# A change to a kernel

A Trainium2 kernel in raw Bass. Each change is traced through the code before it is run; then its result is given, and at the end why.

## The inputs

The reference program's inputs, by name, type and shape:

~~~text
L0_attn_x: float32 [1, 4096, 256]
L0_attn_rms_w: float32 [256]
L0_attn_W_in: float32 [256, 1024]
L0_attn_conv_w: float32 [512, 1, 4]
L0_attn_conv_b: float32 [512]
L0_attn_W_x: float32 [512, 544]
L0_attn_W_dt: float32 [512, 512]
L0_attn_A_log: float32 [512, 16]
L0_attn_W_out: float32 [512, 256]
L0_ffn_w1: float32 [8, 256, 704]
L0_ffn_w3: float32 [8, 256, 704]
L0_ffn_w2: float32 [8, 704, 256]
~~~

## The kernel

This version passes the check below. Parts that the changes do not touch are left out, as marked.

~~~python
import concourse.bass as bass
from concourse import mybir
from contextlib import ExitStack
f32 = mybir.dt.float32
bf16 = mybir.dt.bfloat16
ALU = mybir.AluOpType
ACT = mybir.ActivationFunctionType
def mamba_moe_layer(nc, x, rms_w, W_in, conv_w, conv_b, W_x, W_dt, A_log, W_out, w1, w3, w2, out):
    T, D = x.shape[1], x.shape[2]
    DI, N = A_log.shape
    TAPS = conv_w.shape[2]
    E, _, FF = w1.shape
    P = 128
    TC = T // E
    NT = TC // P
    KD = D // P
    ND = DI // P
    HALO = TAPS - 1
    NG = 2
    GPD = N // NG
    Q = ND * GPD
    NS = Q * NG
    RING = 4
    LAG = 3
    SG = 4
    FT = FF // P
    FR = FF - FT * P
    W = 2 * N
    assert FR * 2 == P and Q % RING == 0 and TC == 512 and 3 * W <= P
    EPS = 1e-5
    ctx = ExitStack()
    with ctx:
        def sb(name, shape, dt=f32):
            return ctx.enter_context(nc.sbuf_tensor(name, shape, dt))
        def pb(name):
            return ctx.enter_context(nc.psum_tensor(name, [P, TC], f32))
        def sem(name):
            return ctx.enter_context(nc.semaphore(name))
        b_all = sb("b_all", [P, N, TC])
        c_all = sb("c_all", [P, N, TC])
        ring = sb("ring", [P, RING, NG, TC])
        dt_ = sb("dt_", [P, ND, TC])
        xs = sb("xs", [P, ND, TC])
# ... lines 44 to 48 left out
        xpre = sb("xpre", [P, ND, HALO + TC])
# ... lines 50 to 52 left out
        xn2 = sb("xn2", [P, NT, D])
        bc_r = sb("bc_r", [3 * W, TC])
        bc_s = sb("bc_s", [3 * W, TC], bf16)
        win = sb("win", [P, KD, 2 * DI])
        wc = sb("wc", [P, ND, DI])
        wbc = sb("wbc", [P, ND, 3, W])
        wout = sb("wout", [P, ND, D])
        cdiag = sb("cdiag", [P, ND, TAPS, P])
        w13 = sb("w13", [P, KD, 2, FT * P])
        w13t = sb("w13t", [P, KD, P])
        w2s = sb("w2s", [P, FT + 1, D])
        ident = sb("ident", [P, P])
        pick = sb("pick", [3 * W, W], bf16)
        a_neg = sb("a_neg", [P, ND, N])
        cw = sb("cw", [P, ND, TAPS])
        cb = sb("cb", [P, ND])
# ... lines 69 to 86 left out
        NB = len(gbank)
        def spread_uses(*ss):
            return [("SP", SG * s + k) for s in ss for k in range(SG)]
        def uses(name, *ks):
            return [(name, k) for k in ks]
        USES = (uses("XT", *range(KD)) + spread_uses(4, 5) + uses("IN", 0, 1) + spread_uses(6) + uses("IN", 2, 3)
                + uses("M", 0, 1) + spread_uses(7) + uses("CV", 0) + uses("RES", 0, 1) + uses("CV", 1) + uses("RES", 2, 3)
                + uses("CV", 2, 3) + uses("OXT", *range(KD)) + uses("BC", 0) + uses("GATE", 0, 1) + uses("DT", 0)
                + uses("GATE", 2, 3) + uses("DT", 1) + uses("GATE", 4) + uses("TAIL", 0) + uses("DT", 2) + uses("UP", 0)
                + uses("DT", 3) + uses("UP", 1, 2, 3, 4) + spread_uses(0) + uses("DOWN", 0) + spread_uses(2)
                + uses("DOWN", 1) + spread_uses(1, 3))
        SPREADS = [(0, 0), (0, 1), (1, 0), (1, 1), (0, 2), (0, 3), (1, 2), (1, 3)]
        assert len(USES) % NB == 0
        PER = len(USES) // NB
        POS = {use: p for p, use in enumerate(USES)}
        OF_BACK = ("M", "OXT", "GATE", "TAIL", "UP", "DOWN")
        full = [sem(f"full{b}") for b in range(NB)]
        free = [sem(f"free{b}") for b in range(NB)]
        def known(i):
            return isinstance(i, int)
        def has_front(i):
            return not known(i) or i < E - 1
        def has_scan(i):
            return not known(i) or 0 <= i < E
        def has_back(i):
            return not known(i) or i >= 1
        def has_next(i):
            return not known(i) or i < E - 2
        def of_scan(use):
            return use[0] == "SP" and use[1] >= N
        def there(use, i):
            return has_scan(i) if of_scan(use) else has_back(i) if use[0] in OF_BACK else has_front(i)
        def uses_of(b, i, before=len(USES)):
            return sum(there(USES[p], i) for p in range(b, before, NB))
        lacking = [2 * PER - uses_of(b, -1) - uses_of(b, 0) for b in range(NB)]
        def nth(i, name, k):
            p = POS[name, k]
            b = p % NB
            if known(i):
                return b, lacking[b] + sum(uses_of(b, j) for j in range(-1, i)) + uses_of(b, i, p) + 1
            return b, (i + 1) * PER + p // NB + 1
        def wait_full(e, i, name, k):
            b, n = nth(i, name, k)
            e.wait_ge(full[b], n)
            return gbank[b]
        def wait_read(e, i, name, k):
            b, n = nth(i, name, k)
            e.wait_ge(free[b], n)
        def wait_free(e, i, name, k):
            b, n = nth(i, name, k)
            e.wait_ge(free[b], n - 1)
            return gbank[b]
        def wait_spread(e, c, which, n):
            k = SPREADS.index((which, n // SG)) * SG + n % SG
            wait_read(e, c if k >= N else c - 1, "SP", k)
        def filled(ins, name, k):
            ins.then_inc(full[POS[name, k] % NB], 1)
        def read_out(ins, name, k):
            ins.then_inc(free[POS[name, k] % NB], 1)
        events = []
        class Event:
            def __init__(self, name, number):
                self.sem, self.number = sem("s_" + name), number
                events.append(self)
            def wait(self, e, c, j=None):
                n = (c + 1) * self.number + (self.number if j is None else j)
                if not known(n) or n > self.number:
                    e.wait_ge(self.sem, n)
            def by(self, ins):
                ins.then_inc(self.sem, 1)
        x_in, x1_in, w13_in, w2_in, stored = (Event(n, k) for n, k in (
            ("x_in", 16), ("x1_in", 16), ("w13_in", 64), ("w2_in", 32), ("stored", 16)))
        bn_ok = Event("bn_ok", 1)
        stats = Event("stats", 1)
        scales = Event("scales", 11)
        kept_ok = Event("kept_ok", 2)
        xn_ok = Event("xn_ok", NT)
        halo_ok = Event("halo_ok", 1)
        xs_ok = Event("xs_ok", 2)
        soft = Event("soft", 3 * ND)
        dt_ok = Event("dt_ok", ND)
        bc_ok = Event("bc_ok", 4)
        u_ok = Event("u_ok", ND)
        uk_ok = Event("uk_ok", ND - 2)
        sr_ok = Event("sr_ok", 1)
        bu_ok = Event("bu_ok", Q)
        e_ok = Event("e_ok", NS)
        h_ok = Event("h_ok", NS)
        st_ok = Event("st_ok", Q)
        ch_ok = Event("ch_ok", 2 * Q)
        y_ok = Event("y_ok", Q)
        yg_ok = Event("yg_ok", ND)
        x1a_ok = Event("x1a_ok", NT)
        bn2_ok = Event("bn2_ok", 1)
        stats2 = Event("stats2", 1)
        scales2 = Event("scales2", 4)
        xn2_ok = Event("xn2_ok", NT)
        silu_ok = Event("silu_ok", 3)
        tail_ok = Event("tail_ok", 1)
        s_ld = [sem(f"s_ld{n}") for n in range(4)]
        s_id = sem("s_id")
        s_c = sem("s_c")
        s_ca = sem("s_ca")
        s_tr = sem("s_tr")
        s_tc = sem("s_tc")
        POOL_CONSTS, DVE_CONSTS = 17, KD + ND * TAPS + 3
        block = ctx.enter_context(nc.Block())
        def rows(t, c):
            return t[0, bass.ds(c * TC, TC), :].rearrange("(b p) d -> p b d", p=P)
        def run(e, table, group=None, before=None, always=False):
            def iteration(i):
                on = {"next": (has_next(i), i + 2), "handed": (not known(i) or i < E, i + 1), "front": (has_front(i), i + 1),
                      "scan": (has_scan(i), i), "back": (has_back(i), i - 1)}
                if has_scan(i) and before:
                    before(i)
                for q in range(Q):
                    if group and (always or has_scan(i)):
                        group(i, q)
                    for at, part, job in table:
                        if at == q and on[part][0]:
                            job(on[part][1], i)
            for _, part, job in table:
                if part == "next":
                    job(0, -2)
            iteration(-1)
            iteration(0)
            with e.Fori(1, E - 2) as i:
                iteration(i)
            for i in range(E - 2, E + 1):
                iteration(i)
        @block.sync
        def _(e):
            for ev in events:
                e.sem_inc(ev.sem, ev.number)
            for b in range(NB):
                e.sem_inc(full[b], lacking[b])
                e.sem_inc(free[b], lacking[b])
            def load_x(c):
                e.dma_start(xin[:, :, :], rows(x, c)).then_inc(x_in.sem, 16)
            def load_x1(c):
                e.dma_start(x1[:, :, :], rows(x, c)).then_inc(x1_in.sem, 16)
            def load_w13(c):
                for j, w in enumerate((w1, w3)):
                    src = w[bass.ds(c, 1), :, :].rearrange("a (k p) f -> p (a k) f", p=P)
                    e.dma_start(w13[:, :, j, :], src[:, :, 0:FT * P]).then_inc(w13_in.sem, 16)
                    e.dma_start(w13t[:, :, j * FR:(j + 1) * FR], src[:, :, FT * P:FF]).then_inc(w13_in.sem, 16)
            def load_w2(c):
                e.dma_start(w2s[:, 0:FT, :], w2[bass.ds(c, 1), 0:FT * P, :].rearrange("a (k p) d -> p (a k) d", p=P)).then_inc(w2_in.sem, 16)
                e.dma_start(w2s[P - FR:P, FT:FT + 1, :], w2[bass.ds(c, 1), FT * P:FF, :].rearrange("a p d -> p a d")).then_inc(w2_in.sem, 16)
            load_x(0)
            e.dma_start(cw[:, :, :], conv_w.rearrange("(d p) a k -> p d (a k)", p=P)).then_inc(s_ld[0], 16)
            e.dma_start(cb[:, :], conv_b.rearrange("(d p) -> p d", p=P), allow_slow_non_contiguous=True).then_inc(s_ld[0], 16)
            e.dma_start(rw[:, :], rms_w.rearrange("(d p) -> p d", p=P), allow_slow_non_contiguous=True).then_inc(s_ld[0], 16)
            e.dma_start(a_neg[:, :, :], A_log.rearrange("(d p) n -> p d n", p=P)).then_inc(s_ld[0], 16)
            e.dma_start(wx_ld, W_x.rearrange("(k p) n -> p k n", p=P)).then_inc(s_ld[1], 16)
            e.dma_start(win[:, :, :], W_in.rearrange("(k p) n -> p k n", p=P)).then_inc(s_ld[3], 16)
            e.dma_start(wdt_ld, W_dt.rearrange("(k p) n -> p k n", p=P)).then_inc(s_ld[2], 16)
            e.dma_start(wout[:, :, :], W_out.rearrange("(k p) n -> p k n", p=P)).then_inc(s_ld[3], 16)
            load_x1(0)
            load_w13(0)
            load_w2(0)
            def next_x(i):
                xs_ok.wait(e, i + 1, 1)
                load_x(i + 2)
            def back(i):
                if not known(i) or i < E:
                    wait_full(e, i, "UP", FT - 1)
                    load_w13(i)
                    wait_full(e, i, "DOWN", NT // 2 - 1)
                    load_w2(i)
                wait_read(e, i, "DOWN", NT // 2 - 1)
                e.dma_start(rows(out, i - 1), x1[:, :, :]).then_inc(stored.sem, 16)
                stored.wait(e, i - 1)
                if not known(i) or i < E:
                    load_x1(i)
            next_x(-1)
            next_x(0)
            with e.Fori(1, E - 2) as i:
                next_x(i)
                back(i)
            for i in range(E - 2, E + 1):
                back(i)
        @block.gpsimd
        def _(e):
            made = [0]
            def step(ins):
                made[0] += 1
                ins.then_inc(s_id, 1)
                e.wait_ge(s_id, made[0])
# ... lines 276 to 292 left out
            def hand_on(c, i):
                if not known(c) or c < E:
                    scales.wait(e, c)
                x1a_ok.wait(e, c - 2)
                kept_ok.by(e.tensor_tensor(kept[:, 1, :, :], kept[:, 0, :, :], zeros, ALU.add))
                kept_ok.wait(e, c, 1)
                if not known(c) or c < E:
                    kept_ok.by(e.tensor_tensor(kept[:, 0, :, :], st[:, 9:11, :], zeros, ALU.add))
            def front(c, i):
                j = [0]
                def then(ins):
                    j[0] += 1
                    scales.by(ins)
                    scales.wait(e, c, j[0])
# ... lines 307 to 317 left out
                then(e.tensor_tensor(s, r, r2, ALU.mult))
                then(e.tensor_tensor(nm, m, minus, ALU.mult))
                then(e.tensor_tensor(bs, nm, s, ALU.mult))
                then(e.tensor_tensor(br, nm, r, ALU.mult))
                then(e.tensor_tensor(rp, r, one, ALU.add))
            def group(c, q):
                slot, n = ring[:, q % RING, :, :], q % GPD * NG
                st_ok.wait(e, c, q + 1)
                if q < GPD:
                    for k in range(n, n + NG):
                        wait_spread(e, c, 1, k)
                ch_ok.by(e.tensor_tensor(slot, slot, c_all[:, n:n + NG, :], ALU.mult))
                ch_ok.wait(e, c, 2 * q + 1)
                ch_ok.by(e.tensor_tensor(slot[:, 0, :], slot[:, 0, :], slot[:, 1, :], ALU.add))
            def back(c, i):
                def then(ins, j):
                    scales2.by(ins)
                    scales2.wait(e, c, j)
                stats2.wait(e, c)
                xn2_ok.wait(e, c - 1)
                then(e.tensor_tensor(st2[:, 0, :], mv2[:, :, 1], eps, ALU.add), 1)
                then(e.tensor_tensor(st2[:, 1, :], st2[:, 0, :], mhalf, ALU.pow), 2)
                then(e.tensor_tensor(st2[:, 2, :], mv2[:, :, 0], minus, ALU.mult), 3)
                then(e.tensor_tensor(st2[:, 3, :], st2[:, 2, :], st2[:, 1, :], ALU.mult), 4)
            table = [(8, "back", back), (24, "handed", hand_on), (24, "next", front)]
            run(e, table, group)
        @block.vector
        def _(e):
            e.wait_ge(s_ld[1], 16)
            for r in range(3):
                e.tensor_copy(wbc[:, :, r, :], wx_ld[:, :, DI:DI + W]).then_inc(s_c, 1)
# ... lines 349 to 351 left out
            e.wait_ge(s_ld[0], 64)
            e.wait_ge(s_ld[3], 32)
            for k in range(KD):
                e.tensor_scalar(win[:, k, :], win[:, k, :], rw[:, k:k + 1], None, ALU.mult).then_inc(s_c, 1)
            e.wait_ge(s_id, POOL_CONSTS)
            for d in range(ND):
                for k in range(TAPS):
                    e.tensor_scalar(cdiag[:, d, k, :], ident[:, :], cw[:, d, k:k + 1], None, ALU.mult).then_inc(s_c, 1)
            for k in range(ND):
                e.wait_ge(s_tr, ND + k + 1)
                e.tensor_copy(wc[:, k, :], gbank[k][:, :]).then_inc(s_tc, 1)
            def take():
                e.tensor_copy(taken[:, :], rw[0:1, 0:1])
            def row_stats(c, src, tmp, dst, first, second):
                for b in range(NT):
                    last = e.bn_stats(tmp[:, b, :], src[:, b, :])
                first.by(last)
                first.wait(e, c)
                take()
                for b in range(NT):
                    last = e.bn_aggr(dst[:, b, :], tmp[:, b, :])
                second.by(last)
            def x_stats(c, i):
                x_in.wait(e, c)
                stats.wait(e, c - 1)
                scales.wait(e, c - 1)
                row_stats(c, xin, bn, mv, bn_ok, stats)
            def split_bc(c, i):
                bank = wait_full(e, i, "BC", 0)
                bc_ok.wait(e, c - 1)
                bc_ok.by(e.tensor_copy(bc_s[:, :], bank[0:3 * W, :]))
                bc_ok.wait(e, c, 1)
                read_out(e.tensor_tensor(bc_r[:, :], bank[0:3 * W, :], bc_s[:, :], ALU.subtract), "BC", 0)
                wait_read(e, i, "BC", 0)
                for r in (1, 2):
                    bc_ok.by(e.tensor_copy(bc_s[r * W:(r + 1) * W, :], bc_r[r * W:(r + 1) * W, :]))
                bc_ok.wait(e, c, 3)
                third = slice(2 * W, 3 * W)
                bc_ok.by(e.tensor_tensor(bc_s[third, :], bc_r[third, :], bc_s[third, :], ALU.subtract))
            def dt_of(d):
                def job(c, i):
                    soft.wait(e, c, 3 * (d + 1))
                    dt_ok.by(e.scalar_tensor_tensor(dt_[:, d, :], xpre[:, d, HALO:HALO + TC], 0.0, dt_[:, d, :], ALU.max, ALU.add))
                return job
            def keep_u(c, i):
                dt_ok.wait(e, c)
                u_ok.wait(e, c - 1)
                for d in range(2, ND):
                    uk_ok.by(e.tensor_tensor(u_kept[:, d - 2, :], dt_[:, d, :], xs[:, d, :], ALU.mult))
            def u_of(c, d):
                bu_ok.wait(e, c, d * GPD)
                if d < 2:
                    dt_ok.wait(e, c, d + 1)
                    xs_ok.wait(e, c, 1)
                    u_ok.by(e.tensor_tensor(ubank[:, :], dt_[:, d, :], xs[:, d, :], ALU.mult))
                else:
                    uk_ok.wait(e, c, d - 1)
                    u_ok.by(e.tensor_copy(ubank[:, :], u_kept[:, d - 2, :]))
            def bu(c, q):
                n = q % GPD * NG
                u_ok.wait(e, c, q // GPD + 1)
                y_ok.wait(e, c, q - RING + 1)
                if q < GPD:
                    for k in range(n, n + NG):
                        wait_spread(e, c, 0, k)
                bu_ok.by(e.tensor_tensor(ring[:, q % RING, :, :], b_all[:, n:n + NG, :],
                                         ubank[:, :].unsqueeze(1).broadcast_to([P, NG, TC]), ALU.mult))
            def start(c):
                u_of(c, 0)
                bu(c, 0)
            def group(c, q):
                bu_ok.wait(e, c, q + 1)
                st_ok.wait(e, c - 1, q + 1)
                for n in range(NG):
                    j = q * NG + n
                    e_ok.wait(e, c, j + 1)
                    row = ring[:, q % RING, n, :]
                    h_ok.by(e.tensor_tensor_scan(row, ebank[j % 2][:, :], row, initial=state[:, q, n:n + 1],
                                                 op0=ALU.mult, op1=ALU.add))
                if q + 1 < Q:
                    if (q + 1) % GPD == 0:
                        u_of(c, (q + 1) // GPD)
                    bu(c, q + 1)
                h_ok.wait(e, c, NG * (q + 1))
                st_ok.by(e.tensor_copy(state[:, q, :], ring[:, q % RING, :, TC - 1]))
            def gated(d):
                def job(c, i):
                    y_ok.wait(e, c, GPD * (d + 1))
                    sr_ok.wait(e, c)
                    yg_ok.by(e.tensor_tensor(sres[:, d, :], ybank[:, :], sres[:, d, :], ALU.mult))
                return job
            def add_rows(name, t, ready):
                def job(c, i):
                    bank = wait_full(e, i, name, t)
                    ready.wait(e, c)
                    two = x1[:, 2 * t:2 * t + 2, :]
                    read_out(e.tensor_tensor(two, two, bank[:, :].rearrange("p (b d) -> p b d", b=2), ALU.add), name, t)
                return job
            def x1_stats(c, i):
                for t in range(NT // 2):
                    wait_read(e, i, "M", t)
                stats2.wait(e, c - 1)
                scales2.wait(e, c - 1)
                row_stats(c, x1, bn2, mv2, bn2_ok, stats2)
            def hidden(f):
                def job(c, i):
                    silu_ok.wait(e, c, 2)
                    bank = wait_full(e, i, "UP", f)
                    read_out(e.tensor_tensor(hb[:, f, :], hb[:, f, :], bank[:, :], ALU.mult), "UP", f)
                return job
            def hidden_tail(c, i):
                silu_ok.wait(e, c, 3)
                wait_read(e, i, "TAIL", 0)
                tail_ok.by(e.tensor_tensor(hb[FR:P, FT, :], hb[FR:P, FT, :], up_t[FR:P, :], ALU.mult))
            table = [(2, "back", gated(ND - 1)), (4, "scan", dt_of(ND - 1)), (5, "scan", keep_u),
                     (6, "back", add_rows("M", 0, x1a_ok)), (6, "back", add_rows("M", 1, x1a_ok)), (7, "back", x1_stats),
                     (14, "front", split_bc), (17, "front", dt_of(0)), (19, "front", dt_of(1)), (22, "next", x_stats),
                     (22, "back", hidden_tail), (23, "back", hidden(0)), (24, "back", hidden(1)), (25, "front", dt_of(2)),
                     (25, "back", hidden(2)), (26, "back", hidden(3)), (26, "back", hidden(4)),
                     (28, "back", add_rows("DOWN", 0, xn2_ok)), (30, "back", add_rows("DOWN", 1, xn2_ok))]
            table += [(GPD * (d + 1) + 2, "scan", gated(d)) for d in range(ND - 1)]
            run(e, table, group, before=start)
        @block.scalar
        def _(e):
            LOG_EXP = "natural_log_exp_and_others"
            e.preload_act_table_set(LOG_EXP)
# ... lines 478 to 481 left out
            e.wait_ge(s_ca, 2)
            e.wait_ge(s_c, DVE_CONSTS)
            e.wait_ge(s_id, POOL_CONSTS)
            def group(c, q):
                d = q // GPD
                dt_ok.wait(e, c, d + 1)
                for n in range(NG):
                    j = q * NG + n
                    h_ok.wait(e, c, j - 1)
                    k = q % GPD * NG + n
                    e_ok.by(e.activation(ebank[j % 2][:, :], dt_[:, d, :], ACT.Exp, scale=a_neg[:, d, k:k + 1]))
            def move(name, k, i, dst, bias=None):
                bank = wait_full(e, i, name, k)
                if bias is None:
                    ins = e.activation(dst, bank[:, :], ACT.Copy)
                else:
                    ins = e.activation(dst, bank[:, :], ACT.Identity, bias=bias)
                read_out(ins, name, k)
            def normal(c, i):
                scales.wait(e, c)
                for b in range(NT):
                    xn_ok.by(e.activation(xin[:, b, :], xin[:, b, :], ACT.Identity,
                                          bias=st[:, 8, b:b + 1], scale=st[:, 6, b:b + 1]))
            def turned(name):
                def job(c, i):
                    for k in range(KD):
                        move(name, k, i, xT[:, k, :])
                return job
            def before_conv(*ds):
                def job(c, i):
                    for d in ds:
                        dt_ok.wait(e, c - 1, d + 1)
                        move("IN", d, i, xpre[:, d, HALO:HALO + TC])
                return job
            def res(*ds):
                def job(c, i):
                    sr_ok.wait(e, c - 1)
                    for d in ds:
                        move("RES", d, i, sres_n[:, d, :])
                return job
            def convolved(*ds):
                def job(c, i):
                    for d in ds:
                        if d < 2:
                            u_ok.wait(e, c - 1, d + 1)
                        else:
                            uk_ok.wait(e, c - 1, d - 1)
                        move("CV", d, i, xs[:, d, :], bias=cb[:, d:d + 1])
                return job
            def front_silus(c, i):
                halo_ok.by(e.activation(xpre[:, :, 0:HALO], xpre[:, :, TC:TC + HALO], ACT.Copy))
                e.preload_act_table(ACT.Silu)
                halo_ok.wait(e, c)
                xs_ok.by(e.activation(xs[:, :, :], xs[:, :, :], ACT.Silu))
                xs_ok.by(e.activation(sres_n[:, :, :], sres_n[:, :, :], ACT.Silu))
                e.preload_act_table_set(LOG_EXP)
            def dt_raw(d):
                return lambda c, i: move("DT", d, i, xpre[:, d, HALO:HALO + TC])
            def softplus(d):
                def job(c, i):
                    e_ok.wait(e, c - 1, GPD * NG * (d + 1))
                    if d < 2:
                        u_ok.wait(e, c - 1, d + 1)
                    else:
                        uk_ok.wait(e, c - 1, d - 1)
                    if d < ND - 1:
                        wait_read(e, i, "DT", d)
                    else:
                        wait_read(e, i - 1, "SP", N - 1)
                    soft.by(e.activation(dt_[:, d, :], xpre[:, d, HALO:HALO + TC], ACT.Abs))
                    soft.wait(e, c, 3 * d + 1)
                    soft.by(e.activation(dt_[:, d, :], dt_[:, d, :], ACT.Exp, scale=-1.0))
                    soft.wait(e, c, 3 * d + 2)
                    soft.by(e.activation(dt_[:, d, :], dt_[:, d, :], ACT.Ln, bias=1.0))
                return job
            def spread(s):
                which, g = SPREADS[s]
                def job(c, i):
                    (bu_ok, ch_ok)[which].wait(e, c - 1, (1, 2)[which] * (Q - GPD + (g + 1) * SG // NG))
                    for k in range(SG):
                        move("SP", SG * s + k, i, (b_all, c_all)[which][:, SG * g + k, :])
                return job
            def res_on(c, i):
                xs_ok.wait(e, c)
                if has_back(i):
                    wait_full(e, i, "M", NT // 2 - 1)
                sr_ok.by(e.activation(sres[:, :, :], sres_n[:, :, :], ACT.Copy))
            def residual(c, i):
                x1_in.wait(e, c)
                kept_ok.wait(e, c + 1, 1)
                for b in range(NT):
                    x1a_ok.by(e.activation(x1[:, b, :], x1[:, b, :], ACT.Identity,
                                           bias=kept[:, 1, 0, b:b + 1], scale=kept[:, 1, 1, b:b + 1]))
            def normal2(c, i):
                scales2.wait(e, c)
                for b in range(NT):
                    xn2_ok.by(e.activation(xn2[:, b, :], x1[:, b, :], ACT.Identity,
                                           bias=st2[:, 3, b:b + 1], scale=st2[:, 1, b:b + 1]))
            def gate(*fs):
                def job(c, i):
                    for f in fs:
                        move("GATE", f, i, hb[:, f, :])
                return job
            def tails(c, i):
                bank = wait_full(e, i, "TAIL", 0)
                silu_ok.by(e.activation(hb[FR:P, FT, :], bank[0:FR, :], ACT.Copy))
                read_out(e.activation(up_t[FR:P, :], bank[FR:P, :], ACT.Copy), "TAIL", 0)
            def gate_silus(c, i):
                e.preload_act_table(ACT.Silu)
                wait_read(e, i, "TAIL", 0)
                silu_ok.by(e.activation(hb[:, 0:FT, :], hb[:, 0:FT, :], ACT.Silu))
                silu_ok.by(e.activation(hb[FR:P, FT, :], hb[FR:P, FT, :], ACT.Silu))
                e.preload_act_table_set(LOG_EXP)
            table = [(1, "front", turned("XT")), (1, "scan", spread(4)), (2, "scan", spread(5)), (2, "front", before_conv(0)),
                     (3, "front", before_conv(1)), (3, "scan", softplus(ND - 1)), (4, "scan", spread(6)),
                     (4, "front", before_conv(2)), (5, "front", before_conv(3)), (5, "back", residual), (7, "scan", spread(7)),
                     (7, "scan", res_on), (8, "front", convolved(0)), (8, "front", res(0, 1)), (9, "front", convolved(1)),
                     (10, "front", res(2, 3)), (10, "back", normal2), (11, "front", convolved(2)), (12, "front", convolved(3)),
                     (12, "front", front_silus), (13, "back", turned("OXT")), (15, "back", gate(0, 1)), (16, "front", dt_raw(0)),
                     (16, "front", softplus(0)), (17, "back", gate(2, 3)), (18, "front", dt_raw(1)), (18, "front", softplus(1)),
                     (19, "back", gate(4)), (20, "back", tails), (20, "back", gate_silus), (21, "front", dt_raw(2)),
                     (23, "front", dt_raw(3)), (24, "front", softplus(2)), (27, "front", spread(0)), (28, "next", normal),
                     (29, "front", spread(2)), (30, "front", spread(1)), (31, "front", spread(3))]
            run(e, table, group)
        @block.tensor
        def _(e):
            def product(out_ap, terms):
                for n, (a, b) in enumerate(terms):
                    last = e.matmul(out_ap, a, b, start=(n == 0), stop=(n == len(terms) - 1))
                return last
            def cols(n):
                return slice(n * P, (n + 1) * P)
            e.wait_ge(s_id, POOL_CONSTS)
            e.wait_ge(s_ld[1], 16)
            for j in range(ND):
# ... lines 617 to 621 left out
            for k in range(ND):
                product(gbank[k][:, :], [(wxT[:, j, cols(k)], wdt_ld[:, j, :]) for j in range(ND)]).then_inc(s_tr, 1)
            e.wait_ge(s_tc, 2 * ND)
            e.wait_ge(s_c, DVE_CONSTS)
            e.wait_ge(s_ca, 2)
            def group(i, q):
                c, q = (i, q - LAG) if q >= LAG else (i - 1, q - LAG + Q)
                if not has_scan(c):
                    return
                if q % GPD == 0:
                    yg_ok.wait(e, c, q // GPD)
                ch_ok.wait(e, c, 2 * (q + 1))
                y_ok.by(e.matmul(ybank[:, :], ident[:, :], ring[:, q % RING, 0, :],
                                 start=(q % GPD == 0), stop=(q % GPD == GPD - 1)))
            def turn(name, src, done):
                def job(c, i):
                    done.wait(e, c)
                    for k in range(KD):
                        bank = wait_free(e, i, name, k)
                        for b in range(NT):
                            last = e.transpose(bank[:, cols(b)], src[:, b, cols(k)], ident[:, :])
                        filled(last, name, k)
                return job
            def project_in(name, *ds):
                def job(c, i):
                    if (name, ds[0]) == ("IN", 0):
                        for k in range(KD):
                            wait_read(e, i, "XT", k)
                    for d in ds:
                        m = d + (ND if name == "RES" else 0)
                        bank = wait_free(e, i, name, d)
                        filled(product(bank[:, :], [(win[:, k, cols(m)], xT[:, k, :]) for k in range(KD)]), name, d)
                return job
            def convolve(d):
                def job(c, i):
                    if POS["IN", d] % NB != POS["CV", d] % NB:
                        wait_read(e, i, "IN", d)
                    bank = wait_free(e, i, "CV", d)
                    filled(product(bank[:, :], [(cdiag[:, d, k, :], xpre[:, d, k:k + TC]) for k in range(TAPS)]), "CV", d)
                return job
            def bc(c, i):
                xs_ok.wait(e, c, 1)
                bank = wait_free(e, i, "BC", 0)
                filled(product(bank[0:3 * W, :], [(wbc[:, k, :, :].rearrange("p r n -> p (r n)"), xs[:, k, :]) for k in range(ND)]), "BC", 0)
            def dt_in(d):
                def job(c, i):
                    bank = wait_free(e, i, "DT", d)
                    filled(product(bank[:, :], [(wc[:, k, cols(d)], xs[:, k, :]) for k in range(ND)]), "DT", d)
                return job
            def spread(s):
                which, g = SPREADS[s]
                def job(c, i):
                    bc_ok.wait(e, c)
                    for k in range(SG):
                        n = which * N + SG * g + k
                        bank = wait_free(e, i, "SP", SG * s + k)
                        filled(e.matmul(bank[:, :], pick[:, n:n + 1].broadcast_to([3 * W, P]), bc_s[:, :], start=True, stop=True),
                               "SP", SG * s + k)
                return job
            def project(t):
                def job(c, i):
                    yg_ok.wait(e, c)
                    bank = wait_free(e, i, "M", t)
                    for b in range(2):
                        last = product(bank[:, b * D:(b + 1) * D], [(sres[:, k, cols(2 * t + b)], wout[:, k, :]) for k in range(ND)])
                    filled(last, "M", t)
                return job
            def expand(name, *fs):
                def job(c, i):
                    if (name, fs[0]) == ("GATE", 0):
                        w13_in.wait(e, c)
                        for k in range(KD):
                            wait_read(e, i, "OXT", k)
                    for f in fs:
                        bank = wait_free(e, i, name, f)
                        filled(product(bank[:, :], [(w13[:, k, int(name == "UP"), cols(f)], xT[:, k, :]) for k in range(KD)]), name, f)
                return job
            def tail(c, i):
                bank = wait_free(e, i, "TAIL", 0)
                filled(product(bank[:, :], [(w13t[:, k, :], xT[:, k, :]) for k in range(KD)]), "TAIL", 0)
            def contract(t):
                def job(c, i):
                    w2_in.wait(e, c)
                    tail_ok.wait(e, c)
                    if t == 0:
                        wait_read(e, i, "UP", FT - 1)
                    bank = wait_free(e, i, "DOWN", t)
                    for b in range(2):
                        tok = cols(2 * t + b)
                        last = product(bank[:, b * D:(b + 1) * D], [(hb[:, f, tok], w2s[:, f, :]) for f in range(FT)]
                                       + [(hb[FR:P, FT, tok], w2s[FR:P, FT, :])])
                    filled(last, "DOWN", t)
                return job
            table = [(0, "front", turn("XT", xin, xn_ok)), (0, "scan", spread(4)), (1, "scan", spread(5)),
                     (1, "front", project_in("IN", 0)), (2, "front", project_in("IN", 1)), (2, "scan", spread(6)),
                     (3, "front", project_in("IN", 2)), (3, "front", project_in("IN", 3)), (4, "back", project(0)),
                     (5, "back", project(1)), (6, "scan", spread(7)), (6, "front", convolve(0)),
                     (7, "front", project_in("RES", 0, 1)), (8, "front", convolve(1)), (9, "front", project_in("RES", 2, 3)),
                     (10, "front", convolve(2)), (11, "front", convolve(3)), (12, "back", turn("OXT", xn2, xn2_ok)),
                     (13, "front", bc), (14, "back", expand("GATE", 0, 1)), (15, "front", dt_in(0)),
                     (16, "back", expand("GATE", 2, 3)), (17, "front", dt_in(1)), (18, "back", expand("GATE", 4)),
                     (19, "back", tail), (20, "front", dt_in(2)), (21, "back", expand("UP", 0)), (22, "front", dt_in(3)),
                     (23, "back", expand("UP", 1)), (24, "back", expand("UP", 2)), (25, "back", expand("UP", 3, 4)),
                     (26, "front", spread(0)), (27, "back", contract(0)), (28, "front", spread(2)), (29, "back", contract(1)),
                     (30, "front", spread(1)), (31, "front", spread(3))]
            run(e, table, group, always=True)
_INS = ["L0_attn_x", "L0_attn_rms_w", "L0_attn_W_in", "L0_attn_conv_w", "L0_attn_conv_b", "L0_attn_W_x", "L0_attn_W_dt",
        "L0_attn_A_log", "L0_attn_W_out", "L0_ffn_w1", "L0_ffn_w3", "L0_ffn_w2"]
def kernel(**inputs):
    import numpy as _np
    import concourse.bacc as _bacc
# ... lines 733 to 736 left out
    for name in _INS:
        a = _np.ascontiguousarray(inputs[name])
        arrays[f"in_{name}_dram"] = a
        args.append(nc.dram_tensor(f"in_{name}_dram", a.shape, _mybir.dt.from_np(a.dtype), kind="ExternalInput").ap())
    shape = inputs["L0_attn_x"].shape
    args.append(nc.dram_tensor("out_dram", shape, f32, kind="ExternalOutput").ap())
# ... lines 743 to 746 left out
~~~

## The check

Each version is built for the chip and then run in the instruction-level simulator with its race detector on. The run must end, and the outputs must be finite and agree with the reference within bounds. A version can fail by a data race, a semaphore race, a deadlock, NaN or inf, wrong values, a read of memory that it has not written, or a refusal by the build. The simulator fills memory that was never written with NaN and refuses most reads of bytes that still belong to an earlier tile.

## Change 1, to the kernel above

~~~diff
--- before.py
+++ after.py
@@ -22,6 +22,7 @@
     NS = Q * NG
     RING = 4
     LAG = 3
+    OWN = (9, 12, 20)
     SG = 4
     FT = FF // P
     FR = FF - FT * P
@@ -57,7 +58,7 @@
         wc = sb("wc", [P, ND, DI])
         wbc = sb("wbc", [P, ND, 3, W])
         wout = sb("wout", [P, ND, D])
-        cdiag = sb("cdiag", [P, ND, TAPS, P])
+        cdiag = sb("cdiag", [P, ND, TAPS - 1, P])
         w13 = sb("w13", [P, KD, 2, FT * P])
         w13t = sb("w13t", [P, KD, P])
         w2s = sb("w2s", [P, FT + 1, D])
@@ -90,11 +91,11 @@
         def uses(name, *ks):
             return [(name, k) for k in ks]
         USES = (uses("XT", *range(KD)) + spread_uses(4, 5) + uses("IN", 0, 1) + spread_uses(6) + uses("IN", 2, 3)
-                + uses("M", 0, 1) + spread_uses(7) + uses("CV", 0) + uses("RES", 0, 1) + uses("CV", 1) + uses("RES", 2, 3)
-                + uses("CV", 2, 3) + uses("OXT", *range(KD)) + uses("BC", 0) + uses("GATE", 0, 1) + uses("DT", 0)
-                + uses("GATE", 2, 3) + uses("DT", 1) + uses("GATE", 4) + uses("TAIL", 0) + uses("DT", 2) + uses("UP", 0)
-                + uses("DT", 3) + uses("UP", 1, 2, 3, 4) + spread_uses(0) + uses("DOWN", 0) + spread_uses(2)
-                + uses("DOWN", 1) + spread_uses(1, 3))
+                + uses("M", 0) + spread_uses(7) + uses("M", 1) + uses("CV", 0) + uses("RES", 0) + uses("CV", 1) + uses("RES", 1, 2)
+                + uses("CV", 2, 3) + uses("RES", 3) + uses("OXT", *range(KD)) + uses("BC", 0) + uses("GATE", 0, 1) + uses("DT", 0)
+                + uses("GATE", 2) + uses("DT", 1) + uses("GATE", 3, 4) + uses("TAIL", 0) + uses("DT", 2) + uses("UP", 0)
+                + uses("DT", 3) + uses("UP", 1, 2, 3, 4) + uses("DOWN", 0) + spread_uses(0) + uses("DOWN", 1)
+                + spread_uses(2, 1, 3))
         SPREADS = [(0, 0), (0, 1), (1, 0), (1, 1), (0, 2), (0, 3), (1, 2), (1, 3)]
         assert len(USES) % NB == 0
         PER = len(USES) // NB
@@ -162,7 +163,7 @@
         kept_ok = Event("kept_ok", 2)
         xn_ok = Event("xn_ok", NT)
         halo_ok = Event("halo_ok", 1)
-        xs_ok = Event("xs_ok", 2)
+        xs_ok = Event("xs_ok", ND + 1)
         soft = Event("soft", 3 * ND)
         dt_ok = Event("dt_ok", ND)
         bc_ok = Event("bc_ok", 4)
@@ -173,7 +174,8 @@
         e_ok = Event("e_ok", NS)
         h_ok = Event("h_ok", NS)
         st_ok = Event("st_ok", Q)
-        ch_ok = Event("ch_ok", 2 * Q)
+        ch_ok = Event("ch_ok", 2 * (Q - len(OWN)))
+        cho_ok = Event("cho_ok", 2 * len(OWN))
         y_ok = Event("y_ok", Q)
         yg_ok = Event("yg_ok", ND)
         x1a_ok = Event("x1a_ok", NT)
@@ -183,13 +185,19 @@
         xn2_ok = Event("xn2_ok", NT)
         silu_ok = Event("silu_ok", 3)
         tail_ok = Event("tail_ok", 1)
+        def wait_ch(e, c, q):
+            own = sum(o <= q for o in OWN)
+            if q in OWN:
+                cho_ok.wait(e, c, 2 * own)
+            else:
+                ch_ok.wait(e, c, 2 * (q + 1 - own))
         s_ld = [sem(f"s_ld{n}") for n in range(4)]
         s_id = sem("s_id")
         s_c = sem("s_c")
         s_ca = sem("s_ca")
         s_tr = sem("s_tr")
         s_tc = sem("s_tc")
-        POOL_CONSTS, DVE_CONSTS = 17, KD + ND * TAPS + 3
+        POOL_CONSTS, DVE_CONSTS = 17, KD + ND * (TAPS - 1) + 3
         block = ctx.enter_context(nc.Block())
         def rows(t, c):
             return t[0, bass.ds(c * TC, TC), :].rearrange("(b p) d -> p b d", p=P)
@@ -246,7 +254,7 @@
             load_w13(0)
             load_w2(0)
             def next_x(i):
-                xs_ok.wait(e, i + 1, 1)
+                xs_ok.wait(e, i + 1, ND)
                 load_x(i + 2)
             def back(i):
                 if not known(i) or i < E:
@@ -321,13 +329,15 @@
                 then(e.tensor_tensor(br, nm, r, ALU.mult))
                 then(e.tensor_tensor(rp, r, one, ALU.add))
             def group(c, q):
+                if q in OWN:
+                    return
                 slot, n = ring[:, q % RING, :, :], q % GPD * NG
                 st_ok.wait(e, c, q + 1)
                 if q < GPD:
                     for k in range(n, n + NG):
                         wait_spread(e, c, 1, k)
                 ch_ok.by(e.tensor_tensor(slot, slot, c_all[:, n:n + NG, :], ALU.mult))
-                ch_ok.wait(e, c, 2 * q + 1)
+                ch_ok.wait(e, c, 2 * (q - sum(o < q for o in OWN)) + 1)
                 ch_ok.by(e.tensor_tensor(slot[:, 0, :], slot[:, 0, :], slot[:, 1, :], ALU.add))
             def back(c, i):
                 def then(ins, j):
@@ -339,7 +349,7 @@
                 then(e.tensor_tensor(st2[:, 1, :], st2[:, 0, :], mhalf, ALU.pow), 2)
                 then(e.tensor_tensor(st2[:, 2, :], mv2[:, :, 0], minus, ALU.mult), 3)
                 then(e.tensor_tensor(st2[:, 3, :], st2[:, 2, :], st2[:, 1, :], ALU.mult), 4)
-            table = [(8, "back", back), (24, "handed", hand_on), (24, "next", front)]
+            table = [(9, "back", back), (24, "handed", hand_on), (24, "next", front)]
             run(e, table, group)
         @block.vector
         def _(e):
@@ -355,7 +365,7 @@
                 e.tensor_scalar(win[:, k, :], win[:, k, :], rw[:, k:k + 1], None, ALU.mult).then_inc(s_c, 1)
             e.wait_ge(s_id, POOL_CONSTS)
             for d in range(ND):
-                for k in range(TAPS):
+                for k in range(TAPS - 1):
                     e.tensor_scalar(cdiag[:, d, k, :], ident[:, :], cw[:, d, k:k + 1], None, ALU.mult).then_inc(s_c, 1)
             for k in range(ND):
                 e.wait_ge(s_tr, ND + k + 1)
@@ -393,6 +403,16 @@
                     soft.wait(e, c, 3 * (d + 1))
                     dt_ok.by(e.scalar_tensor_tensor(dt_[:, d, :], xpre[:, d, HALO:HALO + TC], 0.0, dt_[:, d, :], ALU.max, ALU.add))
                 return job
+            def convolved(d):
+                def job(c, i):
+                    if d < 2:
+                        u_ok.wait(e, c - 1, d + 1)
+                    else:
+                        uk_ok.wait(e, c - 1, d - 1)
+                    bank = wait_full(e, i, "CV", d)
+                    read_out(e.scalar_tensor_tensor(xs[:, d, :], xpre[:, d, HALO:HALO + TC], cw[:, d, HALO:TAPS], bank[:, :], ALU.mult, ALU.add),
+                             "CV", d)
+                return job
             def keep_u(c, i):
                 dt_ok.wait(e, c)
                 u_ok.wait(e, c - 1)
@@ -402,7 +422,7 @@
                 bu_ok.wait(e, c, d * GPD)
                 if d < 2:
                     dt_ok.wait(e, c, d + 1)
-                    xs_ok.wait(e, c, 1)
+                    xs_ok.wait(e, c, ND)
                     u_ok.by(e.tensor_tensor(ubank[:, :], dt_[:, d, :], xs[:, d, :], ALU.mult))
                 else:
                     uk_ok.wait(e, c, d - 1)
@@ -434,6 +454,14 @@
                     bu(c, q + 1)
                 h_ok.wait(e, c, NG * (q + 1))
                 st_ok.by(e.tensor_copy(state[:, q, :], ring[:, q % RING, :, TC - 1]))
+                if q in OWN:
+                    slot, n = ring[:, q % RING, :, :], q % GPD * NG
+                    if q == OWN[0]:
+                        wait_read(e, c, "SP", 2 * N - 1)
+                    st_ok.wait(e, c, q + 1)
+                    cho_ok.by(e.tensor_tensor(slot, slot, c_all[:, n:n + NG, :], ALU.mult))
+                    cho_ok.wait(e, c, 2 * OWN.index(q) + 1)
+                    cho_ok.by(e.tensor_tensor(slot[:, 0, :], slot[:, 0, :], slot[:, 1, :], ALU.add))
             def gated(d):
                 def job(c, i):
                     y_ok.wait(e, c, GPD * (d + 1))
@@ -464,11 +492,12 @@
                 wait_read(e, i, "TAIL", 0)
                 tail_ok.by(e.tensor_tensor(hb[FR:P, FT, :], hb[FR:P, FT, :], up_t[FR:P, :], ALU.mult))
             table = [(2, "back", gated(ND - 1)), (4, "scan", dt_of(ND - 1)), (5, "scan", keep_u),
-                     (6, "back", add_rows("M", 0, x1a_ok)), (6, "back", add_rows("M", 1, x1a_ok)), (7, "back", x1_stats),
-                     (14, "front", split_bc), (17, "front", dt_of(0)), (19, "front", dt_of(1)), (22, "next", x_stats),
-                     (22, "back", hidden_tail), (23, "back", hidden(0)), (24, "back", hidden(1)), (25, "front", dt_of(2)),
-                     (25, "back", hidden(2)), (26, "back", hidden(3)), (26, "back", hidden(4)),
-                     (28, "back", add_rows("DOWN", 0, xn2_ok)), (30, "back", add_rows("DOWN", 1, xn2_ok))]
+                     (6, "back", add_rows("M", 0, x1a_ok)), (7, "back", add_rows("M", 1, x1a_ok)), (8, "back", x1_stats),
+                     (8, "front", convolved(0)), (10, "front", convolved(1)), (12, "front", convolved(2)), (13, "front", convolved(3)),
+                     (16, "front", split_bc), (19, "front", dt_of(0)), (21, "front", dt_of(1)), (22, "next", x_stats),
+                     (24, "back", hidden_tail), (24, "back", hidden(0)), (25, "front", dt_of(2)),
+                     (26, "back", hidden(1)), (26, "back", hidden(2)), (27, "back", hidden(3)), (27, "back", hidden(4)),
+                     (29, "back", add_rows("DOWN", 0, xn2_ok)), (31, "back", add_rows("DOWN", 1, xn2_ok))]
             table += [(GPD * (d + 1) + 2, "scan", gated(d)) for d in range(ND - 1)]
             run(e, table, group, before=start)
         @block.scalar
@@ -519,20 +548,13 @@
                     for d in ds:
                         move("RES", d, i, sres_n[:, d, :])
                 return job
-            def convolved(*ds):
-                def job(c, i):
-                    for d in ds:
-                        if d < 2:
-                            u_ok.wait(e, c - 1, d + 1)
-                        else:
-                            uk_ok.wait(e, c - 1, d - 1)
-                        move("CV", d, i, xs[:, d, :], bias=cb[:, d:d + 1])
-                return job
             def front_silus(c, i):
+                wait_read(e, i, "CV", ND - 1)
                 halo_ok.by(e.activation(xpre[:, :, 0:HALO], xpre[:, :, TC:TC + HALO], ACT.Copy))
                 e.preload_act_table(ACT.Silu)
                 halo_ok.wait(e, c)
-                xs_ok.by(e.activation(xs[:, :, :], xs[:, :, :], ACT.Silu))
+                for d in range(ND):
+                    xs_ok.by(e.activation(xs[:, d, :], xs[:, d, :], ACT.Silu, bias=cb[:, d:d + 1]))
                 xs_ok.by(e.activation(sres_n[:, :, :], sres_n[:, :, :], ACT.Silu))
                 e.preload_act_table_set(LOG_EXP)
             def dt_raw(d):
@@ -557,7 +579,11 @@
             def spread(s):
                 which, g = SPREADS[s]
                 def job(c, i):
-                    (bu_ok, ch_ok)[which].wait(e, c - 1, (1, 2)[which] * (Q - GPD + (g + 1) * SG // NG))
+                    used = Q - GPD + (g + 1) * SG // NG
+                    if which == 0:
+                        bu_ok.wait(e, c - 1, used)
+                    else:
+                        wait_ch(e, c - 1, used - 1)
                     for k in range(SG):
                         move("SP", SG * s + k, i, (b_all, c_all)[which][:, SG * g + k, :])
                 return job
@@ -595,13 +621,12 @@
             table = [(1, "front", turned("XT")), (1, "scan", spread(4)), (2, "scan", spread(5)), (2, "front", before_conv(0)),
                      (3, "front", before_conv(1)), (3, "scan", softplus(ND - 1)), (4, "scan", spread(6)),
                      (4, "front", before_conv(2)), (5, "front", before_conv(3)), (5, "back", residual), (7, "scan", spread(7)),
-                     (7, "scan", res_on), (8, "front", convolved(0)), (8, "front", res(0, 1)), (9, "front", convolved(1)),
-                     (10, "front", res(2, 3)), (10, "back", normal2), (11, "front", convolved(2)), (12, "front", convolved(3)),
-                     (12, "front", front_silus), (13, "back", turned("OXT")), (15, "back", gate(0, 1)), (16, "front", dt_raw(0)),
-                     (16, "front", softplus(0)), (17, "back", gate(2, 3)), (18, "front", dt_raw(1)), (18, "front", softplus(1)),
-                     (19, "back", gate(4)), (20, "back", tails), (20, "back", gate_silus), (21, "front", dt_raw(2)),
-                     (23, "front", dt_raw(3)), (24, "front", softplus(2)), (27, "front", spread(0)), (28, "next", normal),
-                     (29, "front", spread(2)), (30, "front", spread(1)), (31, "front", spread(3))]
+                     (8, "scan", res_on), (9, "front", res(0)), (11, "back", normal2), (11, "front", res(1, 2)),
+                     (14, "front", res(3)), (14, "front", front_silus), (15, "back", turned("OXT")), (17, "back", gate(0, 1)),
+                     (18, "front", dt_raw(0)), (18, "front", softplus(0)), (19, "back", gate(2)), (20, "front", dt_raw(1)),
+                     (20, "front", softplus(1)), (21, "back", gate(3, 4)), (22, "back", tails), (22, "back", gate_silus),
+                     (23, "front", dt_raw(2)), (24, "front", softplus(2)), (25, "front", dt_raw(3)), (27, "next", normal),
+                     (29, "front", spread(0)), (30, "front", spread(2)), (31, "front", spread(1)), (31, "front", spread(3))]
             run(e, table, group)
         @block.tensor
         def _(e):
@@ -630,7 +655,7 @@
                     return
                 if q % GPD == 0:
                     yg_ok.wait(e, c, q // GPD)
-                ch_ok.wait(e, c, 2 * (q + 1))
+                wait_ch(e, c, q)
                 y_ok.by(e.matmul(ybank[:, :], ident[:, :], ring[:, q % RING, 0, :],
                                  start=(q % GPD == 0), stop=(q % GPD == GPD - 1)))
             def turn(name, src, done):
@@ -657,10 +682,10 @@
                     if POS["IN", d] % NB != POS["CV", d] % NB:
                         wait_read(e, i, "IN", d)
                     bank = wait_free(e, i, "CV", d)
-                    filled(product(bank[:, :], [(cdiag[:, d, k, :], xpre[:, d, k:k + TC]) for k in range(TAPS)]), "CV", d)
+                    filled(product(bank[:, :], [(cdiag[:, d, k, :], xpre[:, d, k:k + TC]) for k in range(TAPS - 1)]), "CV", d)
                 return job
             def bc(c, i):
-                xs_ok.wait(e, c, 1)
+                xs_ok.wait(e, c, ND)
                 bank = wait_free(e, i, "BC", 0)
                 filled(product(bank[0:3 * W, :], [(wbc[:, k, :, :].rearrange("p r n -> p (r n)"), xs[:, k, :]) for k in range(ND)]), "BC", 0)
             def dt_in(d):
@@ -714,16 +739,16 @@
                 return job
             table = [(0, "front", turn("XT", xin, xn_ok)), (0, "scan", spread(4)), (1, "scan", spread(5)),
                      (1, "front", project_in("IN", 0)), (2, "front", project_in("IN", 1)), (2, "scan", spread(6)),
-                     (3, "front", project_in("IN", 2)), (3, "front", project_in("IN", 3)), (4, "back", project(0)),
-                     (5, "back", project(1)), (6, "scan", spread(7)), (6, "front", convolve(0)),
-                     (7, "front", project_in("RES", 0, 1)), (8, "front", convolve(1)), (9, "front", project_in("RES", 2, 3)),
-                     (10, "front", convolve(2)), (11, "front", convolve(3)), (12, "back", turn("OXT", xn2, xn2_ok)),
-                     (13, "front", bc), (14, "back", expand("GATE", 0, 1)), (15, "front", dt_in(0)),
-                     (16, "back", expand("GATE", 2, 3)), (17, "front", dt_in(1)), (18, "back", expand("GATE", 4)),
-                     (19, "back", tail), (20, "front", dt_in(2)), (21, "back", expand("UP", 0)), (22, "front", dt_in(3)),
-                     (23, "back", expand("UP", 1)), (24, "back", expand("UP", 2)), (25, "back", expand("UP", 3, 4)),
-                     (26, "front", spread(0)), (27, "back", contract(0)), (28, "front", spread(2)), (29, "back", contract(1)),
-                     (30, "front", spread(1)), (31, "front", spread(3))]
+                     (3, "front", project_in("IN", 2)), (4, "front", project_in("IN", 3)), (5, "back", project(0)),
+                     (6, "scan", spread(7)), (6, "back", project(1)), (7, "front", convolve(0)),
+                     (8, "front", project_in("RES", 0)), (9, "front", convolve(1)), (10, "front", project_in("RES", 1, 2)),
+                     (11, "front", convolve(2)), (12, "front", convolve(3)), (13, "front", project_in("RES", 3)),
+                     (14, "back", turn("OXT", xn2, xn2_ok)), (15, "front", bc), (16, "back", expand("GATE", 0, 1)),
+                     (17, "front", dt_in(0)), (18, "back", expand("GATE", 2)), (19, "front", dt_in(1)),
+                     (20, "back", expand("GATE", 3, 4)), (21, "back", tail), (22, "front", dt_in(2)), (23, "back", expand("UP", 0)),
+                     (24, "front", dt_in(3)), (25, "back", expand("UP", 1, 2)), (26, "back", expand("UP", 3, 4)),
+                     (27, "back", contract(0)), (28, "front", spread(0)), (29, "back", contract(1)),
+                     (30, "front", spread(2)), (30, "front", spread(1)), (31, "front", spread(3))]
             run(e, table, group, always=True)
 _INS = ["L0_attn_x", "L0_attn_rms_w", "L0_attn_W_in", "L0_attn_conv_w", "L0_attn_conv_b", "L0_attn_W_x", "L0_attn_W_dt",
         "L0_attn_A_log", "L0_attn_W_out", "L0_ffn_w1", "L0_ffn_w3", "L0_ffn_w2"]
~~~

### Trace

1. The diff in order.
- `OWN = (9, 12, 20)`: new list of ring groups.
- `cdiag` loses a tap, [P, ND, 3, P]; `DVE_CONSTS` follows.
- `USES`: new order of M, CV, RES, GATE, DOWN and SP over the `gbank` banks, with `full`/`free`.
- `xs_ok` counts ND+1; `ch_ok` shrinks to 2*(Q-3); `cho_ok` is new; `wait_ch` picks between them.
- Sync `next_x` waits for `xs_ok` ND.
- Pool `group` skips OWN; its `back` moves from 8 to 9.
- Vector: new `convolved` (writes `xs`, reads `xpre`, `cw`, a CV bank), OWN products in `group`, new step numbers.
- Scalar: `convolved` removed, `front_silus` waits for CV 3 and adds `cb`, new steps.
- Tensor: three-tap convolution, `wait_ch`, new steps.

2. Sizes. `two` takes two rows of D from a 512-column bank, so D=256 and KD=2. ND=4, N=16, GPD=8, Q=32, NT=4, FT=5. `USES` has 2+32+4+2+4+4+2+1+5+4+1+5+2 = 68 entries. `assert len(USES) % NB == 0`, the use of `gbank[3]` and the 8 PSUM banks leave NB=4, so PER=17.

3. New positions: XT 0-1, SP16-23 2-9, IN0-1 10-11, SP24-27 12-15, IN2-3 16-17, M0 18, SP28-31 19-22, M1 23, CV0 24, RES0 25, CV1 26, RES1-2 27-28, CV2-3 29-30, RES3 31, OXT 32-33, BC 34, GATE0-1 35-36, DT0 37, GATE2 38, DT1 39, GATE3-4 40-41, TAIL 42, DT2 43, UP0 44, DT3 45, UP1-4 46-49, DOWN0 50, SP0-3 51-54, DOWN1 55, SP8-11 56-59, SP4-7 60-63, SP12-15 64-67. Does the tensor table fill in this order? Steps 0 to 31 read off as the same list, with 27 DOWN0, 28 spread(0), 29 DOWN1, 30 spread(2) and spread(1), 31 spread(3). It does.

4. Are the split counts right? Pool at q=10 waits `2 * (10 - 1) + 1` = 19; nine earlier groups gave 18, and its multiply gives 19. `wait_ch(c, 10)` asks for 20. For q=12, `own` is 2 and `cho_ok` 4 is asked; the vector engine's middle wait is 2*1+1=3. `spread` uses `used - 1` of 25, 27, 29 or 31, none in OWN. The counts close.

5. Does the vector `convolved` read written bytes? `xpre[:, d, HALO:]` comes from the scalar IN move. IN and CV banks differ for every d (2/0, 3/2, 0/1, 1/2), so `convolve` does `wait_read(e, i, "IN", d)` and the vector engine then waits for CV full. `cw` is ordered by `e.wait_ge(s_ld[0], 64)`. Two SBUF operands and one PSUM tensor input are within the Trainium skill's limit of one PSUM tensor input per VectorE instruction ("PSUM — Partial Sum Buffer"). This closes.

6. Can the halo copy overwrite `xpre` too early? `wait_read(e, i, "CV", ND - 1)` follows a vector read that waited for all four CV fills, so the convolutions have finished. The bias moved into Silu, with `xs_ok` rising ND times; readers ask for ND. This closes. The removed scalar waits on `u_ok` and `uk_ok` reappear in the vector `convolved`.

7. Is there a cycle among the engines? Each engine runs `group(q)` before its jobs at q.
- The tensor group at step q multiplies index q-3, so after it `y_ok` has q-2 increments of this chunk.
- The vector group q issues `bu(c, q + 1)`, which does `y_ok.wait(e, c, q - RING + 1)` with its own q one higher: a count of q-2. So vector jobs at q are reached only after the tensor group at step q, hence after the tensor jobs at q-1.
- Therefore a tensor job at r may depend on vector jobs at r or earlier. A dependence on a vector job at r+1 closes a cycle, except at 31, where `if q + 1 < Q` drops the `bu`.

8. Bank reuse, use p behind p-4. SP31 (22, step 6) needs M0, read by vector step 6: allowed. RES1 (27, step 10) needs M1, vector 7. RES2 needs CV0, vector 8. CV3 (30, step 12) needs CV1, vector 10. OXT1 (33, step 14) needs CV2, vector 12. BC (34, step 15) needs CV3, vector 13. GATE2 (38, step 18) needs BC, vector 16. UP3 (48, step 26) needs UP0, vector 24. DOWN0 (50, step 27) needs UP1, and `wait_read(e, i, "UP", FT - 1)` needs vector 27: allowed.

9. SP3 is position 54, bank 2; DOWN0 is position 50, bank 2. Tensor step 28 runs `spread(0)`, whose fourth trip is `wait_free(e, i, "SP", 3)`. For i=1, n-1 = 2*17+13 = 47 on `free[2]`, and the 47th increment is the read of DOWN0. Which step reads it? `(29, "back", add_rows("DOWN", 0, xn2_ok))` on the vector engine: one step later than the tensor wait.

10. Could the vector engine still reach that job? Its group 29 first issues `bu(c, 30)`, which waits for `y_ok` at 30-4+1 = 27 in the chunk. The tensor group at step 28 multiplied index 25, the 26th. Index 26 is multiplied at step 29, behind the blocked `spread(0)` in the tensor program. `bu(c, 30)` does need it, as slot 30 % 4 = 2 is index 26's slot. So:
- tensor step 28 waits for the read of DOWN0 at vector step 29;
- vector step 29 waits for `y_ok` 27 from tensor step 29.
Neither wait depends on timing.

11. Does it occur in a real iteration? It needs scan, back and front together. i=0 has no back, so DOWN0 is absent and `lacking` covers its count. i=1, the first trip of `Fori(1, E - 2)`, has all three. As a comparison, before the change DOWN0 was filled at 27 and read at vector 28, and the use four later, SP11, was filled at tensor step 28: equal steps, which is allowed.

12. Remaining places. SP11 (59, step 30) needs DOWN1 from vector step 31. Vector group 31 has no `bu`, and group 30's wait is 28, given by tensor group 30 before its jobs; that closes. Vector OWN at 9 waits for SP31, read by scalar step 7; that closes. The body of Pool `front` is partly left out, and nothing here rests on it.

13. Weighing: the data paths and semaphore counts closed, and iterations -1 and 0 showed no blocking. At i=1 the tensor and vector engines wait on each other on every schedule, at SP3 against DOWN0. The forecast is a deadlock.

Verdict before the run: it deadlocks (chance of passing: 4 in 100).

### Result

The version deadlocked.

~~~text
DeadlockException: Deadlock detected!
simulate(): machine quiescent with 11 timeline(s) still parked — deadlock:
  Core 0: ACT waits for PE, PE waits for ACT.
  The program has branches, so an instruction said to be still to come may never run.
  Core 0: ACT is stuck at I-4485 (Activation, kernel.py:525): full2 (Sem102) is 47 and must be >= 48. PE I-5579 (Matmult, kernel.py:703) adds 1 on each pass of its loop, and PE is stuck in that loop at I-5944; 47 more instructions would add to it.
  Core 0: PE is stuck at I-5944 (Matmult, kernel.py:703): free2 (Sem106) is 46 and must be >= 47. ACT I-3977 (Activation, kernel.py:525) adds 1 on each pass of its loop, and ACT is stuck in that loop at I-4485; 47 more instructions would add to it.
  Core 0: DVE is stuck at I-2483 (TensorTensor, kernel.py:437): s_y_ok (Sem132) is 90 and must be >= 91. PE I-5551 (Matmult, kernel.py:659) adds 1 on each pass of its loop, and PE is stuck in that loop at I-5944; 98 more instructions would add to it.
  C
~~~

## Trying a fix

Steps 9 to 11: PE's `free2` 47 is DOWN0's read, DVE's `s_y_ok` 91 is 64+27, ACT's `full2` 48 is SP3. Step 12 misses that SP11 hides a like cycle: DOWN1's read at vector 31 needs scalar group 31, behind `spread(2)`. Both reads must come one step earlier.

~~~diff
--- before.py
+++ after.py
@@ -498,5 +498,5 @@
                      (24, "back", hidden_tail), (24, "back", hidden(0)), (25, "front", dt_of(2)),
                      (26, "back", hidden(1)), (26, "back", hidden(2)), (27, "back", hidden(3)), (27, "back", hidden(4)),
-                     (29, "back", add_rows("DOWN", 0, xn2_ok)), (31, "back", add_rows("DOWN", 1, xn2_ok))]
+                     (28, "back", add_rows("DOWN", 0, xn2_ok)), (30, "back", add_rows("DOWN", 1, xn2_ok))]
             table += [(GPD * (d + 1) + 2, "scan", gated(d)) for d in range(ND - 1)]
             run(e, table, group, before=start)
~~~

Vector group 28 needs `y_ok` 26, given before tensor jobs at 28; group 30 needs 28, given before those at 30. The fills come at tensor steps 27 and 29, and scalar group 30 precedes `spread(2)`, so both cycles open. No count or size changes. Retracing all 68 bank uses and the scalar waits finds no other cycle. A race in code not yet reached, or in left-out lines, remains the risk. Chance of passing: 90 in 100.

The patched version passed the check.

The pass bears out that reading DOWN0 at 28 and DOWN1 at 30 ends the deadlock, a cure that keeps the new `USES` order; it was not run on a chip. Neither move was tested alone, so the second cycle rests on the code. "Both reads must come one step earlier" is too strong: filling `spread(0)` at tensor step 29 would let DOWN0's read stay at 29. The patch gives up one step of slack between each DOWN fill and its read.

## Why change 1 failed

The rule is the code's: each engine runs its group, then that step's jobs, in program order, so a bank's fill may need only a read that has no wait before it, in its engine's program, for something behind that fill. The same holds through a third engine: the scans of vector group 31 need `e_ok` from scalar group 31, so the scalar jobs at 30 must not wait for a fill that needs a vector job at 31. Before the change DOWN1's bank was next filled by SP7 at tensor step 30, with its read at vector 30. A chip would hang too, since the same semaphores can never be met; not run.

The trace in hindsight. The forecast was right. Steps 9 and 10 decided it, and the printed counts settle them. The message pairs ACT with PE because ACT also adds to `free2`, but the missing increment 47 is DOWN0's read, which stands in the DVE program behind its wait for `s_y_ok`.

Step 12 is false: "Vector group 31 has no `bu`, and group 30's wait is 28 ... that closes." Vector group 31 also waits for `e_ok` 63 and 64 of its chunk, from scalar group 31, which stands behind `(30, "front", spread(2))`. That is a second cycle, not run separately.

Step 7's "except at 31" fails for the same reason. The patched version reads DOWN1 at 30, where group 30 needs `e_ok` only up to 62, so it lacks this cycle.

To carry over. When use order or step numbers of rotating banks change, follow each bank's previous reader through every wait that stands before it in its engine's program, in groups and jobs alike, including waits on third engines such as `e_ok`, and check that none leads back to the fill that needs the read.
